# A change to a kernel

A Trainium2 kernel in raw Bass. Each change is traced through the code before it is run; then its result is given, and at the end why.

## The inputs

The reference program's inputs, by name, type and shape:

~~~text
x: float32 [8, 112, 256]
ctx_768: float32 [8, 375, 192]
g_xattn: float32 [1]
g_ffn: float32 [1]
L0_xattn_Wq: float32 [256, 256]
L0_xattn_bq: float32 [256]
L0_xattn_Wk: float32 [192, 256]
L0_xattn_bk: float32 [256]
L0_xattn_Wv: float32 [192, 256]
L0_xattn_bv: float32 [256]
L0_xattn_Wo: float32 [256, 256]
L0_xattn_bo: float32 [256]
L0_ffn_wg: float32 [256, 8]
L0_ffn_W: float32 [8, 256, 256]
L0_ffn_b: float32 [8, 256]
~~~

## The kernel

This version passes the check below. Parts that the changes do not touch are left out, as marked.

~~~python
from contextlib import ExitStack
import concourse.bass as bass
from concourse import mybir
F32 = mybir.dt.float32
BF16 = mybir.dt.bfloat16
I32 = mybir.dt.int32
ALU = mybir.AluOpType
ACT = mybir.ActivationFunctionType
AX = mybir.AxisListType
B, NQ, D = 8, 112, 256
NK, DC = 375, 192
H, HD = 16, 16
E, CAP = 8, 112
SLOTS = E * CAP
EPS = 1e-5
SCALE = HD ** -0.5
KC = DC // 2
CHUNKS = [(0, 128), (128, 128), (256, NK - 256)]
NCH = len(CHUNKS)
G = H // 4
UNITS = G * NCH
QC = NK
KQ = NK + NQ
K_PART = (0, 0, 0, 1, 1, 2)
Q_PART = (0, 1, 2, 0, 1, 0)
PROD = HD * len(K_PART)
FAR = 4096
RING = 3
AT_K1, AT_Q1, AT_SPLIT1 = (1, 2), (3, 4), 5
FIRST_HEADS = 1
AT_V2, AT_V2E = (6, 7), 9
AT_MAXT = 10
AT_ROUTE = 3
EARLY = 3
LAST = B - 1
ROW = 2 * D + 2
X1, GATE, TOKEN = D, 2 * D, 2 * D + 1
def heads_of(unit):
    at = 2 * (unit - FIRST_HEADS)
    return range(max(at, 0), min(at + 2, H))
def build(nc, x, ctxT, gx, gf, wq, bq, wk, wv, wo, bo, wg, wT, be, out):
    slots = nc.dram_tensor("slots", (SLOTS, ROW), F32).ap()
    out_rows = out.rearrange("b n d -> (b n) d")
    with ExitStack() as stack:
        def sb(name, shape, dt=F32):
            return stack.enter_context(nc.sbuf_tensor(name, shape, dt))
        def sem(name):
            return stack.enter_context(nc.semaphore(name))
# ... lines 49 to 52 left out
        wo_sb = sb("wo_sb", [128, 2, D])
        bo_sb = sb("bo_sb", [NQ, D])
        tbo = sb("tbo", [NQ, D])
        wg_sb = sb("wg_sb", [128, 2, E])
        wT_sb = sb("wT_sb", [128, E, 2, D])
        be_sb = sb("be_sb", [NQ, E, D])
        gate_sb = sb("gate_sb", [NQ, 2])
        tanh_sb = sb("tanh_sb", [NQ, 2])
        ident = sb("ident", [128, 128])
        ones_row = sb("ones_row", [1, NQ])
        k_pad = sb("k_pad", [128, NK], BF16)
        half = sb("half", [NQ, B])
        before = sb("before", [NQ, NQ], BF16)
        every = sb("every", [NQ, NQ], BF16)
        expert_no = sb("expert_no", [NQ, B, E])
        x_sb = sb("x_sb", [NQ, B, D])
        rows = sb("rows", [NQ, B, ROW])
# ... lines 70 to 79 left out
        q6 = sb("q6", [128, RING, H, NQ], BF16)
        v_sb = sb("v_sb", [128, RING, NCH, H, 32])
        nmax = sb("nmax", [NQ, H])
        mparts = sb("mparts", [H, 3, NQ], BF16)
        mrest = sb("mrest", [H, NQ])
        prob = sb("prob", [128, 2, 4 * NQ])
        pvT = sb("pvT", [128, NQ * G])
        rden = sb("rden", [128, NQ * G // 32])
        onT = sb("onT", [128, NQ * 2])
        onorm = sb("onorm", [128, 2, NQ])
        st2 = sb("st2", [NQ, B, 6])
        mv2 = sb("mv2", [NQ, B, 2])
        ve2 = sb("ve2", [NQ, B])
        rs2 = sb("rs2", [NQ, B])
        x2T = sb("x2T", [128, B, 2, NQ])
# ... lines 95 to 98 left out
        maskb = sb("maskb", [NQ, B, E], BF16)
        shifted = sb("shifted", [NQ, B, E])
        expd = sb("expd", [NQ, B, E])
# ... lines 102 to 110 left out
        sc = [stack.enter_context(nc.psum_tensor(f"sc{i}", [128, 512], F32)) for i in range(2)]
        stp = [stack.enter_context(nc.psum_tensor(f"stp{i}", [128, 512], F32)) for i in range(2)]
        pj = [stack.enter_context(nc.psum_tensor(f"pj{i}", [128, 512], F32)) for i in range(2)]
        pv = stack.enter_context(nc.psum_tensor("pv", [128, 512], F32))
        misc = stack.enter_context(nc.psum_tensor("misc", [128, 512], F32))
# ... lines 116 to 126 left out
        s_ident = sem("identity_ready")
# ... lines 128 to 133 left out
        s_rstd = sem("rstd_ready")
# ... lines 135 to 147 left out
        s_ve = sem("v_ready")
        s_sc = sem("scores_in_psum")
        s_max = sem("max_taken")
        s_mT = sem("maxT_in_psum")
        s_mh = sem("max_hi_ready")
        s_mp = sem("max_parts_ready")
        s_mrow = sem("max_rows_laid")
        s_st = sem("scoresT_in_psum")
        s_p = sem("probs_ready")
        s_pv = sem("pv_in_psum")
        s_on = sem("normalised")
        s_op = sem("wo_product_in_psum")
        s_x1 = sem("x1_ready")
        s_outx = sem("x1_in_out")
        s_xn2 = sem("xn2_ready")
        s_wg = sem("wg_loaded")
        s_wT = sem("experts_loaded")
        s_x2T = sem("x2T_in_psum")
        s_x2Te = sem("x2T_ready")
# ... lines 167 to 170 left out
        s_shift = sem("shifted_ready")
        s_exp = sem("router_exp_ready")
        s_place = sem("places_in_psum")
        s_slot = sem("slots_ready")
# ... lines 175 to 182 left out
        s_be = sem("expert_biases_loaded")
# ... lines 184 to 188 left out
            def __init__(self):
                self.n = {}
# ... lines 191 to 199 left out
        def turns(eng, seen, step):
            for t in range(2):
                step(t, t)
            settle(eng, seen)
            with eng.Fori(0, (B - 2) // RING) as i:
                for k in range(RING):
                    step(2 + k, 2 + k + RING * i)
                settle(eng, seen)
            for t in range(B, B + 2):
                step(t, t)
        def front(t):
            return t < B
        def maxima(t):
            return 1 <= t <= B
        def attention(t):
            return t >= 2
        block = stack.enter_context(nc.Block())
        @block.sync
        def _(sp):
# ... lines 219 to 228 left out
            def lay_rows(b, part):
                laid = s_k60 if b == 0 else s_k6
                sp.wait_ge(s_parts, seen(s_parts))
                for j in range(len(K_PART)):
                    at = slice(HD * j, HD * (j + 1))
                    if K_PART[j] == part:
                        sp.dma_start(k6[at, b % RING, :, :],
                                     parts[:, b % RING, part, :, 0:NK]).then_inc(laid, 16)
                    if Q_PART[j] == part:
                        sp.dma_start(q6[at, b % RING, :, :],
                                     parts[:, b % RING, part, :, QC:KQ]).then_inc(laid, 16)
            def step(t, tb):
                if 2 <= t < B:
                    sp.dma_start(ctx_sb[0:KC, t % RING, :, :],
                                 ctx_b[:, bass.ds(tb, 1), :, :]).then_inc(s_ctx, 16)
                if maxima(t):
                    lay_rows(t - 1, 1)
                    lay_rows(t - 1, 2)
                if front(t):
                    lay_rows(t, 0)
                if t == B:
                    sp.wait_ge(s_empty, seen(s_empty))
                    sp.dma_start(slots.rearrange("(e c) d -> c e d", e=E), xin[:, :, :])\
                      .then_inc(s_cleared, 16)
            turns(sp, seen, step)
            out_v = out.rearrange("b n d -> n b d")
            for lo, hi in ((0, LAST), (LAST, B)):
                sp.wait_ge(s_x1, seen(s_x1))
                sp.dma_start(out_v[:, lo:hi, :], rows[:, lo:hi, X1:X1 + D]).then_inc(s_outx, 16)
            sp.wait_ge(s_scat, seen(s_scat, 16 * B))
            for e in range(E):
                sp.dma_start(xin[:, e, :], slots[e * CAP:(e + 1) * CAP, :]).then_inc(s_xin[e], 16)
        @block.tensor
        def _(pe):
            seen = Seen()
            pe.wait_ge(s_ident, seen(s_ident, 3))
            def turn_xn(lo, hi, bank):
                for b in range(lo, hi):
                    pe.wait_ge(s_xn, seen(s_xn))
                    for c in range(2):
                        at = (2 * (b - lo) + c) * NQ
                        mm = pe.transpose(bank[:, at:at + NQ], xn[:, b, c * 128:(c + 1) * 128],
                                          ident[0:NQ, 0:NQ])
                mm.then_inc(s_xnT, 1)
# ... lines 273 to 294 left out
            def project_kq(t, tb, m):
                for c in range(2):
                    project_k(t, m, c)
                for c in range(2):
                    project_q(t, tb, m, c)
# ... lines 300 to 307 left out
            def scores(b3, h):
                pe.wait_ge(s_max, seen(s_max))
                pe.matmul(sc[h % 2][0:NQ, 0:NK], q6[0:PROD, b3, h, :], k6[0:PROD, b3, h, :],
                          start=True, stop=True).then_inc(s_sc, 1)
            def scores_T(b3, n):
                g, c = divmod(n, NCH)
                k0, kn = CHUNKS[c]
                for j in range(4):
                    h = 4 * g + j
                    mm = pe.matmul(stp[n % 2][0:kn, j * NQ:(j + 1) * NQ],
                                   k6[:, b3, h, k0:k0 + kn], q6[:, b3, h, :], start=True, stop=True)
                mm.then_inc(s_st, 1)
            def probs_v(b3, n):
                g, c = divmod(n, NCH)
                kn = CHUNKS[c][1]
                pe.wait_ge(s_p, seen(s_p))
                for j in range(4):
                    mm = pe.matmul(pv[32 * j:32 * j + 32, g * NQ:(g + 1) * NQ],
                                   v_sb[0:kn, b3, c, 4 * g + j, :],
                                   prob[0:kn, n % 2, j * NQ:(j + 1) * NQ],
                                   start=(c == 0), stop=(c == NCH - 1), tile_position=(0, 32 * j))
                if n == UNITS - 1:
                    mm.then_inc(s_pv, 1)
            def turn_xn2(b):
                pe.wait_ge(s_xn2, seen(s_xn2))
                for c in range(2):
                    mm = pe.transpose(sc[b % 2][:, c * NQ:(c + 1) * NQ],
                                      rows[:, b, c * 128:(c + 1) * 128], ident[0:NQ, 0:NQ])
                mm.then_inc(s_x2T, 1)
            def logits(b):
                pe.wait_ge(s_x2Te, seen(s_x2Te))
                for c in range(2):
                    mm = pe.matmul(pj[0][0:NQ, b * E:(b + 1) * E], x2T[:, b, c, :], wg_sb[:, c, :],
                                   start=(c == 0), stop=(c == 1))
                if b >= LAST - 1:
                    mm.then_inc(s_lg, 1)
            def places(lo, hi):
                pe.wait_ge(s_mask, seen(s_mask))
                for b in range(hi - 1):
                    at = max(lo, b + 1)
                    pe.matmul(pj[1][0:NQ, (at - lo) * E:(hi - lo) * E], every[:, :],
                              maskb[:, b:b + 1, :].to_broadcast([NQ, hi - at, E]),
                              start=(b == 0), stop=False, skip_group_check=True)
                pe.matmul(pj[1][0:NQ, 0:(hi - lo) * E], before[:, :], maskb[:, lo:hi, :],
                          start=False, stop=True, skip_group_check=True).then_inc(s_place, 1)
            def lead_in(t, tb):
                project_kq(t, tb, 1)
                if t == 0:
                    pe.wait_ge(s_wv, seen(s_wv, 16))
                for n in (2, 0, 1):
                    for c in range(2):
                        project_v(t, n, c)
                if t == 0:
                    turn_xn(1, 3, sc[0])
                    pe.wait_ge(s_ident, seen(s_ident))
                else:
                    turn_xn(3, 5, sc[1])
                    turn_xn(5, 7, misc)
                    turn_xn(7, 8, sc[0])
                    pe.wait_ge(s_xnTe, seen(s_xnTe, 3))
            def step(t, tb):
                if t == B:
                    pe.wait_ge(s_ve, seen(s_ve, 2))
                if t == B + 1:
                    pe.wait_ge(s_wg, seen(s_wg, 16))
                    pe.wait_ge(s_tri, seen(s_tri, 2))
                for n in range(UNITS):
                    if front(t) and n == 0:
                        project_kq(t, tb, 0)
                    if t < 2 and n == 0:
                        lead_in(t, tb)
                    if attention(t):
                        if n == 0:
                            pe.wait_ge(s_mrow, seen(s_mrow, 48))
                        scores_T((t - 2) % RING, n)
                    if maxima(t):
                        if n == FIRST_HEADS:
                            laid = s_k60 if t == 1 else s_k6
                            pe.wait_ge(laid, seen(laid, 16 * 2 * len(K_PART)))
                        for h in heads_of(n)[0:1]:
                            scores((t - 1) % RING, h)
                    if 2 <= t < B:
                        if n in AT_K1:
                            project_k(t, 1, AT_K1.index(n))
                        if n in AT_Q1:
                            project_q(t, tb, 1, AT_Q1.index(n))
                        if n in AT_V2:
                            project_v(t, 2, AT_V2.index(n))
                    if maxima(t):
                        for h in heads_of(n)[1:2]:
                            scores((t - 1) % RING, h)
                    if maxima(t) and n == AT_MAXT:
                        pe.wait_ge(s_max, seen(s_max, 0) + 2)
                        pe.transpose(misc[0:H, 0:NQ], nmax[:, :], ident[0:NQ, 0:NQ])\
                          .then_inc(s_mT, 1)
                    if attention(t) and n > 0:
                        probs_v((t - 2) % RING, n - 1)
                    if t == B + 1 and AT_ROUTE <= n < AT_ROUTE + LAST:
                        turn_xn2(n - AT_ROUTE)
                    if t == B + 1 and AT_ROUTE < n <= AT_ROUTE + LAST:
                        logits(n - AT_ROUTE - 1)
                if attention(t):
                    probs_v((t - 2) % RING, UNITS - 1)
                if 2 <= t < B:
                    for n in range(2):
                        for c in range(2):
                            project_v(t, n, c)
                if t == 1:
                    pe.wait_ge(s_wo, seen(s_wo, 16))
                    pe.wait_ge(s_pad, seen(s_pad, 17))
                    pe.wait_ge(s_vones, seen(s_vones))
                if t == B + 1:
                    places(0, LAST)
                if attention(t):
                    pe.wait_ge(s_on, seen(s_on))
                    for g in range(2):
                        mm = pe.matmul(misc[0:NQ, 0:D], onorm[:, g, :], wo_sb[:, g, :],
                                       start=(g == 0), stop=(g == 1))
                    mm.then_inc(s_op, 1)
            pe.wait_ge(s_wk, seen(s_wk, 16))
            turns(pe, seen, step)
            turn_xn2(LAST)
            logits(LAST)
            places(LAST, B)
            banks = (pj[0], pj[1], stp[0], stp[1])
            def product(e):
                pe.wait_ge(s_xinTe, seen(s_xinTe))
                if e >= len(banks):
                    pe.wait_ge(s_yb, e - len(banks) + 1)
                for c in range(2):
                    mm = pe.matmul(banks[e % len(banks)][0:CAP, 0:D], xinT[:, e, c, :],
                                   wT_sb[:, e, c, :], start=(c == 0), stop=(c == 1))
                mm.then_inc(s_y, 1)
# ... lines 441 to 451 left out
        def _(act):
# ... lines 453 to 464 left out
            def leave(dst, src, signal):
                nc.scalar.activation(dst, src, ACT.Copy).then_inc(signal, 1)
            def leave_hi(t, m):
                act.wait_ge(s_kq, seen(s_kq))
                leave(parts[:, t % RING, 0, m, :], pj[m][:, 0:KQ], s_hi)
# ... lines 470 to 479 left out
            def leave_v01(t):
                act.wait_ge(s_v, seen(s_v))
                leave(v_sb[:, t % RING, 0:2, :, 0:HD],
                      (stp if t < 2 else pj)[0][:, :].rearrange("p (c h d) -> p c h d", c=2, h=H), s_ve)
            XN_TURNS = (((1, 3, sc[0]),), ((3, 5, sc[1]), (5, 7, misc), (7, 8, sc[0])))
            def step(t, tb):
                for n in range(UNITS):
                    if t == 0 and n == 0:
                        act.wait_ge(s_xnT, seen(s_xnT))
                        leave(xnT[:, 0, :, :].rearrange("p c n -> p (c n)"), misc[:, 0:2 * NQ], s_xnTe)
                    if front(t) and n == 0:
                        leave_hi(t, 0)
                    if attention(t):
                        act.wait_ge(s_st, seen(s_st))
                        kn = CHUNKS[n % NCH][1]
                        nc.scalar.activation(prob[0:kn, n % 2, :], stp[n % 2][0:kn, 0:4 * NQ],
                                             ACT.Exp, scale=SCALE).then_inc(s_p, 1)
                    if front(t) and n == 0:
                        copy_mid(t, 0)
                    if 2 <= t < B:
                        if n == AT_Q1[1]:
                            leave_hi(t, 1)
                        if n == AT_SPLIT1:
                            copy_mid(t, 1)
                        if n == AT_V2E:
                            leave_v2(t)
                    if t < 2 and n == 0:
                        leave_hi(t, 1)
                        copy_mid(t, 1)
                        leave_v2(t)
                        leave_v01(t)
                        for lo, hi, bank in XN_TURNS[t]:
                            act.wait_ge(s_xnT, seen(s_xnT))
                            leave(xnT[:, lo:hi, :, :].rearrange("p b c n -> p (b c n)"),
                                  bank[:, 0:2 * (hi - lo) * NQ], s_xnTe)
                    if maxima(t) and n == AT_MAXT:
                        act.wait_ge(s_mT, seen(s_mT))
                        leave(mparts[:, 0, :], misc[0:H, 0:NQ], s_mh)
                    if t == B + 1 and AT_ROUTE <= n < AT_ROUTE + LAST:
                        b = n - AT_ROUTE
                        act.wait_ge(s_x2T, seen(s_x2T))
                        leave(x2T[:, b, :, :].rearrange("p c n -> p (c n)"), sc[b % 2][:, 0:2 * NQ],
                              s_x2Te)
                if maxima(t):
                    act.wait_ge(s_mp, seen(s_mp))
                    for j in range(3):
                        act.dma_start(q6[PROD + j:PROD + j + 1, (t - 1) % RING, :, :],
                                      mparts[:, j, :]).then_inc(s_mrow, 16)
                if 2 <= t < B:
                    leave_v01(t)
                if t == B:
                    act.dma_start(wg_sb[:, :, :], wg.rearrange("c p e -> p c e")).then_inc(s_wg, 16)
                    act.dma_start(wT_sb[:, :, :, :], wT.rearrange("e c p f -> p e c f"))\
                       .then_inc(s_wT, 16)
                    act.dma_start(be_sb[:, :, :], be.partition_broadcast(NQ)).then_inc(s_be, 16)
            def router_exp(lo, hi):
                act.wait_ge(s_shift, seen(s_shift))
                nc.scalar.activation(expd[:, lo:hi, :], shifted[:, lo:hi, :], ACT.Exp)\
                    .then_inc(s_exp, 1)
            turns(act, seen, step)
            router_exp(0, LAST)
            act.wait_ge(s_x2T, seen(s_x2T))
            leave(x2T[:, LAST, :, :].rearrange("p c n -> p (c n)"), sc[LAST % 2][:, 0:2 * NQ], s_x2Te)
            router_exp(LAST, B)
            for e in range(E):
                act.wait_ge(s_xinT, seen(s_xinT))
                leave(xinT[:, e, :, :].rearrange("p c n -> p (c n)"), sc[e % 2][:, 0:2 * CAP], s_xinTe)
        @block.vector
        def _(dve):
            seen = Seen()
            def link(ins):
                ins.then_inc(s_chain, 1)
                dve.wait_ge(s_chain, seen(s_chain))
            def statistics(lo, hi):
                for b in range(lo, hi):
                    link(nc.vector.bn_stats(st1[:, b, :], x_sb[:, b, :]))
                for b in range(lo, hi):
                    ins = nc.vector.bn_aggr(mv1[:, b, :], st1[:, b, :])
                ins.then_inc(s_stat, 1)
            def normalise(lo, hi):
                dve.wait_ge(s_rstd, seen(s_rstd))
                for b in range(lo, hi):
                    nc.vector.tensor_scalar(xn[:, b, :], x_sb[:, b, :], mv1[:, b, 0:1], rs1[:, b:b + 1],
                                            ALU.subtract, ALU.mult).then_inc(s_xn, 1)
            def route(lo, hi):
                lg = pj[0][0:NQ, lo * E:hi * E].rearrange("p (b e) -> p b e", e=E)
                each = [NQ, hi - lo, E]
                dve.wait_ge(s_lg, seen(s_lg))
                link(nc.vector.tensor_reduce(lmax[:, lo:hi], lg, axis=AX.X, op=ALU.max))
                top = lmax[:, lo:hi].unsqueeze(2).to_broadcast(each)
                nc.vector.tensor_tensor(shifted[:, lo:hi, :], lg, top, ALU.subtract)\
                    .then_inc(s_shift, 1)
                link(nc.vector.tensor_tensor(hit[:, lo:hi, :], lg, top, ALU.is_equal))
                link(nc.vector.scalar_tensor_tensor(cand[:, lo:hi, :], hit[:, lo:hi, :], -float(E),
                                                    expert_no[:, lo:hi, :], ALU.mult, ALU.add))
                link(nc.vector.tensor_reduce(idx[:, lo:hi], cand[:, lo:hi, :], axis=AX.X, op=ALU.min))
                nc.vector.tensor_tensor(maskb[:, lo:hi, :], cand[:, lo:hi, :],
                                        idx[:, lo:hi].unsqueeze(2).to_broadcast(each), ALU.is_equal)\
                    .then_inc(s_mask, 1)
            def assign(lo, hi):
                dve.wait_ge(s_place, seen(s_place))
                before_me = pj[1][0:NQ, 0:(hi - lo) * E].rearrange("p (b e) -> p b e", e=E)
                link(nc.vector.tensor_tensor(own[:, lo:hi, :], before_me, maskb[:, lo:hi, :], ALU.mult))
                link(nc.vector.tensor_reduce(place[:, lo:hi], own[:, lo:hi, :], axis=AX.X, op=ALU.add))
                link(nc.vector.tensor_scalar(kept[:, lo:hi], place[:, lo:hi], float(CAP), None,
                                             ALU.is_lt))
                link(nc.vector.scalar_tensor_tensor(slotf[:, lo:hi], idx[:, lo:hi], float(CAP),
                                                    place[:, lo:hi], ALU.mult, ALU.add))
                link(nc.vector.scalar_tensor_tensor(slot2[:, lo:hi], kept[:, lo:hi], -float(FAR),
                                                    slotf[:, lo:hi], ALU.mult, ALU.add))
                dve.wait_ge(s_exp, seen(s_exp))
                link(nc.vector.tensor_reduce(esum[:, lo:hi], expd[:, lo:hi, :], axis=AX.X, op=ALU.add))
                link(nc.vector.reciprocal(esum[:, lo:hi], esum[:, lo:hi]))
                nc.vector.tensor_scalar(rows[:, lo:hi, GATE], esum[:, lo:hi], tanh_sb[:, 1:2], None,
                                        ALU.mult)
                nc.vector.tensor_scalar(slot[:, lo:hi], slot2[:, lo:hi], float(FAR + E * CAP), None,
                                        ALU.add).then_inc(s_slot, 1)
            def statistics_2(lo, hi):
                for b in range(lo, hi):
                    ins = nc.vector.bn_aggr(mv2[:, b, :], st2[:, b, :])
                ins.then_inc(s_stat, 1)
            def normalise_2(lo, hi):
                dve.wait_ge(s_rstd, seen(s_rstd))
                for b in range(lo, hi):
                    nc.vector.tensor_scalar(rows[:, b, 0:D], rows[:, b, X1:X1 + D], mv2[:, b, 0:1],
                                            rs2[:, b:b + 1], ALU.subtract, ALU.mult).then_inc(s_xn2, 1)
            nc.vector.memset(ctx_sb[KC:128, 0, :, :], 1.0).then_inc(s_ident, 1)
            nc.vector.memset(ones_row[:, :], 1.0).then_inc(s_ident, 1)
            dve.sem_inc(s_max, 2)
            dve.wait_ge(s_x, seen(s_x, 16))
            statistics(0, 1)
            normalise(0, 1)
            def split(t, m):
                dve.wait_ge(s_hi, seen(s_hi))
                if t > 0 and m == 0:
                    dve.wait_ge(s_lo, seen(s_lo))
                nc.vector.tensor_tensor(rest[:, m, :], pj[m][:, 0:KQ],
                                        parts[:, t % RING, 0, m, :], ALU.subtract)\
                    .then_inc(s_rest, 1)
            def step(t, tb):
                if t == B + 1:
                    dve.drain().then_inc(s_x1, 1)
                    statistics_2(0, LAST)
                    normalise_2(0, LAST)
                for n in range(UNITS):
                    if maxima(t):
                        for h in heads_of(n):
                            dve.wait_ge(s_sc, seen(s_sc))
                            nc.vector.tensor_reduce(nmax[:, h:h + 1], sc[h % 2][0:NQ, 0:NK], axis=AX.X,
                                                    op=ALU.max, negate=True).then_inc(s_max, 1)
# ... lines 630 to 636 left out
                    if t == 0 and n == 0:
                        dve.drain().then_inc(s_first, 1)
                        normalise(1, 3)
                        statistics(3, B)
                        normalise(3, B)
                    if maxima(t) and n == AT_MAXT:
                        dve.wait_ge(s_mh, seen(s_mh))
                        link(nc.vector.tensor_tensor(mrest[:, :], misc[0:H, 0:NQ], mparts[:, 0, :],
                                                     ALU.subtract))
                        link(nc.vector.tensor_copy(mparts[:, 1, :], mrest[:, :]))
                        nc.vector.tensor_tensor(mparts[:, 2, :], mrest[:, :], mparts[:, 1, :],
                                                ALU.subtract).then_inc(s_mp, 1)
                if t == 0:
                    dve.wait_ge(s_tanh, seen(s_tanh))
# ... lines 651 to 653 left out
                if t == 1:
                    dve.wait_ge(s_xbo, seen(s_xbo))
                    dve.wait_ge(s_eno, seen(s_eno))
                if t == B + 1:
                    route(0, LAST)
                if attention(t):
                    dve.wait_ge(s_pv, seen(s_pv))
                    blocks = NQ * G // 32
                    turned = pvT[:, :].rearrange("p (k i) -> p k i", i=32)
# ... lines 663 to 668 left out
                                  .to_broadcast([128, 2, blocks // 2, HD]), ALU.mult))
                    nc.vector.transpose(onorm[:, :, :].rearrange("p g n -> p (g n)"), onT[:, :])\
                        .then_inc(s_on, 1)
                if t == B + 1:
                    assign(0, LAST)
                if attention(t):
                    dve.wait_ge(s_op, seen(s_op))
                    tok = bass.ds(tb - 2, 1)
                    link(nc.vector.scalar_tensor_tensor(rows[:, tok, X1:X1 + D], misc[0:NQ, 0:D],
                                                        tanh_sb[:, 0:1], x_sb[:, tok, :],
                                                        ALU.mult, ALU.add))
                    link(nc.vector.bn_stats(st2[:, tok, :], rows[:, tok, X1:X1 + D]))
            turns(dve, seen, step)
            statistics_2(LAST, B)
            dve.drain().then_inc(s_x1, 1)
            normalise_2(LAST, B)
            route(LAST, B)
            assign(LAST, B)
            dve.wait_ge(s_be, seen(s_be, 16))
            banks = (pj[0], pj[1], stp[0], stp[1])
            for e in range(E):
                dve.wait_ge(s_y, seen(s_y))
                nc.vector.tensor_tensor(yb[:, e, :], banks[e % 4][0:CAP, 0:D], be_sb[:, e, :], ALU.add)\
                    .then_inc(s_yb, 1)
# ... lines 693 to 697 left out
        def _(pool):
            seen = Seen()
            def link(ins):
                ins.then_inc(s_pchain, 1)
                pool.wait_ge(s_pchain, seen(s_pchain))
            def rstd(ve, mv, rs, lo, hi):
                pool.wait_ge(s_stat, seen(s_stat))
                link(nc.gpsimd.tensor_scalar(ve[:, lo:hi], mv[:, lo:hi, 1], EPS, None, ALU.add))
                nc.gpsimd.tensor_tensor(rs[:, lo:hi], ve[:, lo:hi], half[:, lo:hi], ALU.pow)\
                    .then_inc(s_rstd, 1)
            def scatter(lo, hi):
                for b in range(lo, hi):
                    nc.gpsimd.indirect_dma_start(
                        slots, bass.IndirectOffsetOnAxis(ap=slot[:, b:b + 1], axis=0), rows[:, b, :],
                        None, bounds_check=SLOTS - 1, oob_is_err=False).then_inc(s_scat, 16)
            link(nc.gpsimd.memset(ident[:, :], 0.0))
            nc.gpsimd.affine_select(out=ident[:, :], in_=ident[:, :], compare_op=ALU.not_equal,
                                    fill=1.0, base=0, pattern=[[-1, 128]],
                                    channel_multiplier=1).then_inc(s_ident, 1)
            link(nc.gpsimd.memset(half[:, :], -0.5))
            link(nc.gpsimd.memset(k_pad[PROD:128, :], 0.0))
            link(nc.gpsimd.memset(k_pad[PROD:PROD + 3, :], 1.0))
            pool.sem_inc(s_kpad, 1)
            rstd(ve1, mv1, rs1, 0, 1)
# ... lines 722 to 725 left out
            def constants():
                nc.gpsimd.memset(v_sb[:, :, :, :, HD:32], 1.0).then_inc(s_vones, 1)
                link(nc.gpsimd.memset(xin[:, :, :], 0.0))
                nc.gpsimd.iota(xin[:, :, TOKEN].bitcast(I32), pattern=[[0, E]], base=FAR,
                               channel_multiplier=0).then_inc(s_empty, 1)
                nc.gpsimd.iota(rows[:, :, TOKEN].bitcast(I32), pattern=[[NQ, B]], base=0,
                               channel_multiplier=1)
                nc.gpsimd.memset(every[:, :], 1.0).then_inc(s_tri, 1)
                link(nc.gpsimd.memset(before[:, :], 1.0))
                nc.gpsimd.affine_select(out=before[:, :], in_=before[:, :], compare_op=ALU.is_gt,
                                        fill=0.0, base=0, pattern=[[1, NQ]],
                                        channel_multiplier=-1).then_inc(s_tri, 1)
                nc.gpsimd.iota(expert_no[:, :, :], pattern=[[0, B], [1, E]], base=0,
                               channel_multiplier=0, allow_small_or_imprecise_dtypes=True)\
                    .then_inc(s_eno, 1)
            def step(t, tb):
                if front(t):
                    for m in range(2):
                        pool.wait_ge(s_mid, seen(s_mid))
                        if m == 1:
                            pool.sem_inc(s_parts, 1)
                        ins = nc.gpsimd.tensor_tensor(parts[:, t % RING, 2, m, :], rest[:, m, :],
                                                      parts[:, t % RING, 1, m, :], ALU.subtract)
                        if m == 0:
                            link(ins)
                            pool.sem_inc(s_lo, 1)
                        if t == 0 and m == 0:
                            rstd(ve1, mv1, rs1, 1, 3)
                    ins.then_inc(s_parts, 1)
                if t == 0:
                    rstd(ve1, mv1, rs1, 3, B)
                    pool.wait_ge(s_tbo, seen(s_tbo))
                    nc.gpsimd.tensor_tensor(x_sb[:, :, :], x_sb[:, :, :],
                                            tbo[:, :].unsqueeze(1).to_broadcast([NQ, B, D]),
                                            ALU.add).then_inc(s_xbo, 1)
                    constants()
                if t == B + 1:
                    rstd(ve2, mv2, rs2, 0, LAST)
            turns(pool, seen, step)
            pool.wait_ge(s_slot, seen(s_slot))
            pool.wait_ge(s_cleared, seen(s_cleared, 16))
            scatter(0, EARLY)
            rstd(ve2, mv2, rs2, LAST, B)
            scatter(EARLY, LAST)
            pool.wait_ge(s_slot, seen(s_slot))
            scatter(LAST, B)
            pool.wait_ge(s_outx, seen(s_outx, 32))
            for e in range(E):
                pool.wait_ge(s_res, seen(s_res))
                nc.gpsimd.indirect_dma_start(
                    out_rows, bass.IndirectOffsetOnAxis(
# ... lines 777 to 779 left out
def kernel(x, ctx_768, g_xattn, g_ffn, L0_xattn_Wq, L0_xattn_bq, L0_xattn_Wk, L0_xattn_bk,
# ... lines 781 to 784 left out
    def by_dim(w):
        w = np.asarray(w)
        lead = w.shape[:-1]
        return w.reshape(*lead, H // 2, 2, HD).transpose(*range(len(lead)), -2, -1, -3).reshape(*lead, D)
# ... lines 789 to 809 left out
    args = [nc.dram_tensor(n, a.shape, mybir.dt.from_np(a.dtype), kind="ExternalInput").ap()
            for n, a in arrays.items()]
    args.append(nc.dram_tensor("out", (B, NQ, D), F32, kind="ExternalOutput").ap())
# ... lines 813 to 815 left out
~~~

## The check

Each version is built for the chip and then run in the instruction-level simulator with its race detector on. The run must end, and the outputs must be finite and agree with the reference within bounds. A version can fail by a data race, a semaphore race, a deadlock, NaN or inf, wrong values, a read of memory that it has not written, or a refusal by the build. The simulator fills memory that was never written with NaN and refuses most reads of bytes that still belong to an earlier tile.

## Change 1, to the kernel above

~~~diff
--- before.py
+++ after.py
@@ -30,9 +30,9 @@
 FIRST_HEADS = 1
 AT_V2, AT_V2E = (6, 7), 9
 AT_MAXT = 10
-AT_ROUTE = 3
-EARLY = 3
-LAST = B - 1
+ROUTED = ((0, B - 2), (B - 2, B - 1), (B - 1, B))
+AT_NORM2, AT_TURN2 = 2, 3
+AT_X1, AT_ASSIGN, AT_NORM6, AT_TURN6, AT_ROUTE6, AT_PLACES6 = 1, 2, 3, 5, 7, 8
 ROW = 2 * D + 2
 X1, GATE, TOKEN = D, 2 * D, 2 * D + 1
 def heads_of(unit):
@@ -59,6 +59,7 @@
         gate_sb = sb("gate_sb", [NQ, 2])
         tanh_sb = sb("tanh_sb", [NQ, 2])
         ident = sb("ident", [128, 128])
+        ident_b = sb("ident_b", [NQ, NQ], BF16)
         ones_row = sb("ones_row", [1, NQ])
         k_pad = sb("k_pad", [128, NK], BF16)
         half = sb("half", [NQ, B])
@@ -80,8 +81,9 @@
         q6 = sb("q6", [128, RING, H, NQ], BF16)
         v_sb = sb("v_sb", [128, RING, NCH, H, 32])
         nmax = sb("nmax", [NQ, H])
-        mparts = sb("mparts", [H, 3, NQ], BF16)
-        mrest = sb("mrest", [H, NQ])
+        mrest = sb("mrest", [NQ, H])
+        mparts = sb("mparts", [NQ, 3, H], BF16)
+        mrows = sb("mrows", [3 * H, NQ], BF16)
         prob = sb("prob", [128, 2, 4 * NQ])
         pvT = sb("pvT", [128, NQ * G])
         rden = sb("rden", [128, NQ * G // 32])
@@ -148,9 +150,10 @@
         s_ve = sem("v_ready")
         s_sc = sem("scores_in_psum")
         s_max = sem("max_taken")
-        s_mT = sem("maxT_in_psum")
-        s_mh = sem("max_hi_ready")
         s_mp = sem("max_parts_ready")
+        s_mT = sem("max_parts_in_psum")
+        s_mrows = sem("max_rows_ready")
+        s_identv = sem("identity_for_dve")
         s_mrow = sem("max_rows_laid")
         s_st = sem("scoresT_in_psum")
         s_p = sem("probs_ready")
@@ -246,13 +249,13 @@
                     lay_rows(t - 1, 2)
                 if front(t):
                     lay_rows(t, 0)
-                if t == B:
+                if t == 1:
                     sp.wait_ge(s_empty, seen(s_empty))
                     sp.dma_start(slots.rearrange("(e c) d -> c e d", e=E), xin[:, :, :])\
                       .then_inc(s_cleared, 16)
             turns(sp, seen, step)
             out_v = out.rearrange("b n d -> n b d")
-            for lo, hi in ((0, LAST), (LAST, B)):
+            for lo, hi in ROUTED:
                 sp.wait_ge(s_x1, seen(s_x1))
                 sp.dma_start(out_v[:, lo:hi, :], rows[:, lo:hi, X1:X1 + D]).then_inc(s_outx, 16)
             sp.wait_ge(s_scat, seen(s_scat, 16 * B))
@@ -261,7 +264,7 @@
         @block.tensor
         def _(pe):
             seen = Seen()
-            pe.wait_ge(s_ident, seen(s_ident, 3))
+            pe.wait_ge(s_ident, seen(s_ident, 4))
             def turn_xn(lo, hi, bank):
                 for b in range(lo, hi):
                     pe.wait_ge(s_xn, seen(s_xn))
@@ -331,7 +334,7 @@
             def turn_xn2(b):
                 pe.wait_ge(s_xn2, seen(s_xn2))
                 for c in range(2):
-                    mm = pe.transpose(sc[b % 2][:, c * NQ:(c + 1) * NQ],
+                    mm = pe.transpose(pj[1][:, c * NQ:(c + 1) * NQ],
                                       rows[:, b, c * 128:(c + 1) * 128], ident[0:NQ, 0:NQ])
                 mm.then_inc(s_x2T, 1)
             def logits(b):
@@ -339,16 +342,16 @@
                 for c in range(2):
                     mm = pe.matmul(pj[0][0:NQ, b * E:(b + 1) * E], x2T[:, b, c, :], wg_sb[:, c, :],
                                    start=(c == 0), stop=(c == 1))
-                if b >= LAST - 1:
+                if b + 1 in (ROUTED[0][1], ROUTED[1][1], ROUTED[2][1]):
                     mm.then_inc(s_lg, 1)
             def places(lo, hi):
                 pe.wait_ge(s_mask, seen(s_mask))
                 for b in range(hi - 1):
                     at = max(lo, b + 1)
-                    pe.matmul(pj[1][0:NQ, (at - lo) * E:(hi - lo) * E], every[:, :],
+                    pe.matmul(sc[1][0:NQ, (at - lo) * E:(hi - lo) * E], every[:, :],
                               maskb[:, b:b + 1, :].to_broadcast([NQ, hi - at, E]),
                               start=(b == 0), stop=False, skip_group_check=True)
-                pe.matmul(pj[1][0:NQ, 0:(hi - lo) * E], before[:, :], maskb[:, lo:hi, :],
+                pe.matmul(sc[1][0:NQ, 0:(hi - lo) * E], before[:, :], maskb[:, lo:hi, :],
                           start=False, stop=True, skip_group_check=True).then_inc(s_place, 1)
             def lead_in(t, tb):
                 project_kq(t, tb, 1)
@@ -365,10 +368,15 @@
                     turn_xn(5, 7, misc)
                     turn_xn(7, 8, sc[0])
                     pe.wait_ge(s_xnTe, seen(s_xnTe, 3))
+            def through_wo():
+                pe.wait_ge(s_on, seen(s_on))
+                for g in range(2):
+                    mm = pe.matmul(misc[0:NQ, 0:D], onorm[:, g, :], wo_sb[:, g, :],
+                                   start=(g == 0), stop=(g == 1))
+                mm.then_inc(s_op, 1)
             def step(t, tb):
                 if t == B:
                     pe.wait_ge(s_ve, seen(s_ve, 2))
-                if t == B + 1:
                     pe.wait_ge(s_wg, seen(s_wg, 16))
                     pe.wait_ge(s_tri, seen(s_tri, 2))
                 for n in range(UNITS):
@@ -378,7 +386,7 @@
                         lead_in(t, tb)
                     if attention(t):
                         if n == 0:
-                            pe.wait_ge(s_mrow, seen(s_mrow, 48))
+                            pe.wait_ge(s_mrow, seen(s_mrow, 16))
                         scores_T((t - 2) % RING, n)
                     if maxima(t):
                         if n == FIRST_HEADS:
@@ -397,15 +405,27 @@
                         for h in heads_of(n)[1:2]:
                             scores((t - 1) % RING, h)
                     if maxima(t) and n == AT_MAXT:
-                        pe.wait_ge(s_max, seen(s_max, 0) + 2)
-                        pe.transpose(misc[0:H, 0:NQ], nmax[:, :], ident[0:NQ, 0:NQ])\
-                          .then_inc(s_mT, 1)
+                        pe.wait_ge(s_mp, seen(s_mp))
+                        pe.matmul(sc[0][0:3 * H, 0:NQ], mparts[:, :, :].rearrange("p j h -> p (j h)"),
+                                  ident_b[:, :], start=True, stop=True).then_inc(s_mT, 1)
                     if attention(t) and n > 0:
                         probs_v((t - 2) % RING, n - 1)
-                    if t == B + 1 and AT_ROUTE <= n < AT_ROUTE + LAST:
-                        turn_xn2(n - AT_ROUTE)
-                    if t == B + 1 and AT_ROUTE < n <= AT_ROUTE + LAST:
-                        logits(n - AT_ROUTE - 1)
+                    if t == B:
+                        if AT_TURN2 <= n < AT_TURN2 + B - 2:
+                            turn_xn2(n - AT_TURN2)
+                        if AT_TURN2 < n <= AT_TURN2 + B - 2:
+                            logits(n - AT_TURN2 - 1)
+                    if t == B + 1:
+                        if n == AT_X1:
+                            through_wo()
+                        if n == AT_ASSIGN:
+                            places(*ROUTED[0])
+                        if n == AT_TURN6:
+                            turn_xn2(B - 2)
+                        if n == AT_TURN6 + 1:
+                            logits(B - 2)
+                        if n == AT_PLACES6:
+                            places(*ROUTED[1])
                 if attention(t):
                     probs_v((t - 2) % RING, UNITS - 1)
                 if 2 <= t < B:
@@ -416,19 +436,13 @@
                     pe.wait_ge(s_wo, seen(s_wo, 16))
                     pe.wait_ge(s_pad, seen(s_pad, 17))
                     pe.wait_ge(s_vones, seen(s_vones))
-                if t == B + 1:
-                    places(0, LAST)
-                if attention(t):
-                    pe.wait_ge(s_on, seen(s_on))
-                    for g in range(2):
-                        mm = pe.matmul(misc[0:NQ, 0:D], onorm[:, g, :], wo_sb[:, g, :],
-                                       start=(g == 0), stop=(g == 1))
-                    mm.then_inc(s_op, 1)
+                if attention(t) and t != B:
+                    through_wo()
             pe.wait_ge(s_wk, seen(s_wk, 16))
             turns(pe, seen, step)
-            turn_xn2(LAST)
-            logits(LAST)
-            places(LAST, B)
+            turn_xn2(B - 1)
+            logits(B - 1)
+            places(*ROUTED[2])
             banks = (pj[0], pj[1], stp[0], stp[1])
             def product(e):
                 pe.wait_ge(s_xinTe, seen(s_xinTe))
@@ -481,6 +495,13 @@
                 act.wait_ge(s_v, seen(s_v))
                 leave(v_sb[:, t % RING, 0:2, :, 0:HD],
                       (stp if t < 2 else pj)[0][:, :].rearrange("p (c h d) -> p c h d", c=2, h=H), s_ve)
+            def leave_x2T(b):
+                act.wait_ge(s_x2T, seen(s_x2T))
+                leave(x2T[:, b, :, :].rearrange("p c n -> p (c n)"), pj[1][:, 0:2 * NQ], s_x2Te)
+            def router_exp(lo, hi):
+                act.wait_ge(s_shift, seen(s_shift))
+                nc.scalar.activation(expd[:, lo:hi, :], shifted[:, lo:hi, :], ACT.Exp)\
+                    .then_inc(s_exp, 1)
             XN_TURNS = (((1, 3, sc[0]),), ((3, 5, sc[1]), (5, 7, misc), (7, 8, sc[0])))
             def step(t, tb):
                 for n in range(UNITS):
@@ -512,35 +533,31 @@
                             act.wait_ge(s_xnT, seen(s_xnT))
                             leave(xnT[:, lo:hi, :, :].rearrange("p b c n -> p (b c n)"),
                                   bank[:, 0:2 * (hi - lo) * NQ], s_xnTe)
+                    if t == 1 and n == 0:
+                        act.dma_start(wg_sb[:, :, :], wg.rearrange("c p e -> p c e")).then_inc(s_wg, 16)
+                        act.dma_start(wT_sb[:, :, :, :], wT.rearrange("e c p f -> p e c f"))\
+                           .then_inc(s_wT, 16)
+                        act.dma_start(be_sb[:, :, :], be.partition_broadcast(NQ)).then_inc(s_be, 16)
                     if maxima(t) and n == AT_MAXT:
                         act.wait_ge(s_mT, seen(s_mT))
-                        leave(mparts[:, 0, :], misc[0:H, 0:NQ], s_mh)
-                    if t == B + 1 and AT_ROUTE <= n < AT_ROUTE + LAST:
-                        b = n - AT_ROUTE
-                        act.wait_ge(s_x2T, seen(s_x2T))
-                        leave(x2T[:, b, :, :].rearrange("p c n -> p (c n)"), sc[b % 2][:, 0:2 * NQ],
-                              s_x2Te)
+                        leave(mrows[:, :], sc[0][0:3 * H, 0:NQ], s_mrows)
+                    if t == B and AT_TURN2 <= n < AT_TURN2 + B - 2:
+                        leave_x2T(n - AT_TURN2)
+                    if t == B + 1 and n == AT_ASSIGN - 1:
+                        router_exp(*ROUTED[0])
+                    if t == B + 1 and n == AT_TURN6:
+                        leave_x2T(B - 2)
+                    if t == B + 1 and n == AT_ROUTE6:
+                        router_exp(*ROUTED[1])
                 if maxima(t):
-                    act.wait_ge(s_mp, seen(s_mp))
-                    for j in range(3):
-                        act.dma_start(q6[PROD + j:PROD + j + 1, (t - 1) % RING, :, :],
-                                      mparts[:, j, :]).then_inc(s_mrow, 16)
+                    act.wait_ge(s_mrows, seen(s_mrows))
+                    act.dma_start(q6[PROD:PROD + 3, (t - 1) % RING, :, :],
+                                  mrows[:, :]).then_inc(s_mrow, 16)
                 if 2 <= t < B:
                     leave_v01(t)
-                if t == B:
-                    act.dma_start(wg_sb[:, :, :], wg.rearrange("c p e -> p c e")).then_inc(s_wg, 16)
-                    act.dma_start(wT_sb[:, :, :, :], wT.rearrange("e c p f -> p e c f"))\
-                       .then_inc(s_wT, 16)
-                    act.dma_start(be_sb[:, :, :], be.partition_broadcast(NQ)).then_inc(s_be, 16)
-            def router_exp(lo, hi):
-                act.wait_ge(s_shift, seen(s_shift))
-                nc.scalar.activation(expd[:, lo:hi, :], shifted[:, lo:hi, :], ACT.Exp)\
-                    .then_inc(s_exp, 1)
             turns(act, seen, step)
-            router_exp(0, LAST)
-            act.wait_ge(s_x2T, seen(s_x2T))
-            leave(x2T[:, LAST, :, :].rearrange("p c n -> p (c n)"), sc[LAST % 2][:, 0:2 * NQ], s_x2Te)
-            router_exp(LAST, B)
+            leave_x2T(B - 1)
+            router_exp(*ROUTED[2])
             for e in range(E):
                 act.wait_ge(s_xinT, seen(s_xinT))
                 leave(xinT[:, e, :, :].rearrange("p c n -> p (c n)"), sc[e % 2][:, 0:2 * CAP], s_xinTe)
@@ -578,7 +595,7 @@
                     .then_inc(s_mask, 1)
             def assign(lo, hi):
                 dve.wait_ge(s_place, seen(s_place))
-                before_me = pj[1][0:NQ, 0:(hi - lo) * E].rearrange("p (b e) -> p b e", e=E)
+                before_me = sc[1][0:NQ, 0:(hi - lo) * E].rearrange("p (b e) -> p b e", e=E)
                 link(nc.vector.tensor_tensor(own[:, lo:hi, :], before_me, maskb[:, lo:hi, :], ALU.mult))
                 link(nc.vector.tensor_reduce(place[:, lo:hi], own[:, lo:hi, :], axis=AX.X, op=ALU.add))
                 link(nc.vector.tensor_scalar(kept[:, lo:hi], place[:, lo:hi], float(CAP), None,
@@ -598,14 +615,23 @@
                 for b in range(lo, hi):
                     ins = nc.vector.bn_aggr(mv2[:, b, :], st2[:, b, :])
                 ins.then_inc(s_stat, 1)
-            def normalise_2(lo, hi):
-                dve.wait_ge(s_rstd, seen(s_rstd))
-                for b in range(lo, hi):
-                    nc.vector.tensor_scalar(rows[:, b, 0:D], rows[:, b, X1:X1 + D], mv2[:, b, 0:1],
-                                            rs2[:, b:b + 1], ALU.subtract, ALU.mult).then_inc(s_xn2, 1)
+            def normalise_2(b):
+                if b in (ROUTED[0][0], ROUTED[1][0], ROUTED[2][0]):
+                    dve.wait_ge(s_rstd, seen(s_rstd))
+                nc.vector.tensor_scalar(rows[:, b, 0:D], rows[:, b, X1:X1 + D], mv2[:, b, 0:1],
+                                        rs2[:, b:b + 1], ALU.subtract, ALU.mult).then_inc(s_xn2, 1)
+            def add_x(b):
+                dve.wait_ge(s_op, seen(s_op))
+                tok = bass.ds(b, 1)
+                link(nc.vector.scalar_tensor_tensor(rows[:, tok, X1:X1 + D], misc[0:NQ, 0:D],
+                                                    tanh_sb[:, 0:1], x_sb[:, tok, :],
+                                                    ALU.mult, ALU.add))
+                link(nc.vector.bn_stats(st2[:, tok, :], rows[:, tok, X1:X1 + D]))
             nc.vector.memset(ctx_sb[KC:128, 0, :, :], 1.0).then_inc(s_ident, 1)
             nc.vector.memset(ones_row[:, :], 1.0).then_inc(s_ident, 1)
             dve.sem_inc(s_max, 2)
+            dve.wait_ge(s_identv, seen(s_identv))
+            nc.vector.tensor_copy(ident_b[:, :], ident[0:NQ, 0:NQ]).then_inc(s_ident, 1)
             dve.wait_ge(s_x, seen(s_x, 16))
             statistics(0, 1)
             normalise(0, 1)
@@ -617,10 +643,9 @@
                                         parts[:, t % RING, 0, m, :], ALU.subtract)\
                     .then_inc(s_rest, 1)
             def step(t, tb):
-                if t == B + 1:
+                if t == B:
                     dve.drain().then_inc(s_x1, 1)
-                    statistics_2(0, LAST)
-                    normalise_2(0, LAST)
+                    statistics_2(*ROUTED[0])
                 for n in range(UNITS):
                     if maxima(t):
                         for h in heads_of(n):
@@ -639,9 +664,24 @@
                         normalise(1, 3)
                         statistics(3, B)
                         normalise(3, B)
+                    if t == B and AT_NORM2 <= n < AT_NORM2 + B - 2:
+                        normalise_2(n - AT_NORM2)
+                    if t == B + 1 and n == AT_X1:
+                        add_x(B - 2)
+                        dve.drain().then_inc(s_x1, 1)
+                        statistics_2(*ROUTED[1])
+                    if t == B + 1 and n == AT_ASSIGN:
+                        assign(*ROUTED[0])
+                    if t == B + 1 and n == AT_NORM6:
+                        normalise_2(B - 2)
+                    if t == B + 1 and n == AT_ROUTE6:
+                        route(*ROUTED[1])
+                    if t == B + 1 and n == AT_PLACES6:
+                        assign(*ROUTED[1])
                     if maxima(t) and n == AT_MAXT:
-                        dve.wait_ge(s_mh, seen(s_mh))
-                        link(nc.vector.tensor_tensor(mrest[:, :], misc[0:H, 0:NQ], mparts[:, 0, :],
+                        dve.drain()
+                        link(nc.vector.tensor_copy(mparts[:, 0, :], nmax[:, :]))
+                        link(nc.vector.tensor_tensor(mrest[:, :], nmax[:, :], mparts[:, 0, :],
                                                      ALU.subtract))
                         link(nc.vector.tensor_copy(mparts[:, 1, :], mrest[:, :]))
                         nc.vector.tensor_tensor(mparts[:, 2, :], mrest[:, :], mparts[:, 1, :],
@@ -654,8 +694,6 @@
                 if t == 1:
                     dve.wait_ge(s_xbo, seen(s_xbo))
                     dve.wait_ge(s_eno, seen(s_eno))
-                if t == B + 1:
-                    route(0, LAST)
                 if attention(t):
                     dve.wait_ge(s_pv, seen(s_pv))
                     blocks = NQ * G // 32
@@ -669,21 +707,16 @@
                                   .to_broadcast([128, 2, blocks // 2, HD]), ALU.mult))
                     nc.vector.transpose(onorm[:, :, :].rearrange("p g n -> p (g n)"), onT[:, :])\
                         .then_inc(s_on, 1)
-                if t == B + 1:
-                    assign(0, LAST)
-                if attention(t):
-                    dve.wait_ge(s_op, seen(s_op))
-                    tok = bass.ds(tb - 2, 1)
-                    link(nc.vector.scalar_tensor_tensor(rows[:, tok, X1:X1 + D], misc[0:NQ, 0:D],
-                                                        tanh_sb[:, 0:1], x_sb[:, tok, :],
-                                                        ALU.mult, ALU.add))
-                    link(nc.vector.bn_stats(st2[:, tok, :], rows[:, tok, X1:X1 + D]))
+                if t == B:
+                    route(*ROUTED[0])
+                elif attention(t):
+                    add_x(tb - 2)
             turns(dve, seen, step)
-            statistics_2(LAST, B)
+            statistics_2(*ROUTED[2])
             dve.drain().then_inc(s_x1, 1)
-            normalise_2(LAST, B)
-            route(LAST, B)
-            assign(LAST, B)
+            normalise_2(B - 1)
+            route(*ROUTED[2])
+            assign(*ROUTED[2])
             dve.wait_ge(s_be, seen(s_be, 16))
             banks = (pj[0], pj[1], stp[0], stp[1])
             for e in range(E):
@@ -715,6 +748,7 @@
                                     fill=1.0, base=0, pattern=[[-1, 128]],
                                     channel_multiplier=1).then_inc(s_ident, 1)
             link(nc.gpsimd.memset(half[:, :], -0.5))
+            pool.sem_inc(s_identv, 1)
             link(nc.gpsimd.memset(k_pad[PROD:128, :], 0.0))
             link(nc.gpsimd.memset(k_pad[PROD:PROD + 3, :], 1.0))
             pool.sem_inc(s_kpad, 1)
@@ -754,22 +788,23 @@
                     ins.then_inc(s_parts, 1)
                 if t == 0:
                     rstd(ve1, mv1, rs1, 3, B)
+                    constants()
                     pool.wait_ge(s_tbo, seen(s_tbo))
                     nc.gpsimd.tensor_tensor(x_sb[:, :, :], x_sb[:, :, :],
                                             tbo[:, :].unsqueeze(1).to_broadcast([NQ, B, D]),
                                             ALU.add).then_inc(s_xbo, 1)
-                    constants()
+                if t == B:
+                    rstd(ve2, mv2, rs2, *ROUTED[0])
                 if t == B + 1:
-                    rstd(ve2, mv2, rs2, 0, LAST)
+                    rstd(ve2, mv2, rs2, *ROUTED[1])
             turns(pool, seen, step)
-            pool.wait_ge(s_slot, seen(s_slot))
             pool.wait_ge(s_cleared, seen(s_cleared, 16))
-            scatter(0, EARLY)
-            rstd(ve2, mv2, rs2, LAST, B)
-            scatter(EARLY, LAST)
-            pool.wait_ge(s_slot, seen(s_slot))
-            scatter(LAST, B)
-            pool.wait_ge(s_outx, seen(s_outx, 32))
+            for n, (lo, hi) in enumerate(ROUTED):
+                if n == 2:
+                    rstd(ve2, mv2, rs2, lo, hi)
+                pool.wait_ge(s_slot, seen(s_slot))
+                scatter(lo, hi)
+            pool.wait_ge(s_outx, seen(s_outx, 48))
             for e in range(E):
                 pool.wait_ge(s_res, seen(s_res))
                 nc.gpsimd.indirect_dma_start(
~~~

### Trace

1. Diff in order.
- Constants: `ROUTED` = (0,6), (6,7), (7,8), plus unit numbers `AT_*`.
- New SBUF: `ident_b`, `mrows`; `mrest` and `mparts` reshaped. Semaphores: `s_mh` gone; `s_mrows` and `s_identv` new; `s_mp` and `s_mT` change roles.
- SP: slot clearing moves from t=8 to t=1; three `s_outx` DMAs.
- PE: `s_ident` count 4; `turn_xn2` goes from `sc[b % 2]` to `pj[1]`; `places` goes from `pj[1]` to `sc[1]`; `through_wo` split out; maxima transposed by a matmul into `sc[0]`; routing of tokens 0..5 moves to t=8.
- ACT: `leave_x2T` reads `pj[1]`; weight DMAs at t=1; one `s_mrow` DMA.
- DVE: `normalise_2(b)`, `add_x`, routing steps rearranged, `ident_b` copy.
- Pool: `s_identv`, `constants()` before the x+bias add, `rstd` split, scatter loop over `ROUTED`, wait of 48.

2. Space. `ident_b` adds 224 bytes a partition and `mrows` 224. `mparts` drops from 3·112·2 = 672 to 3·16·2 = 96, and `mrest` from 448 to 64. The total falls.

3. Is `ident_b` ready when PE reads it? Pool issues the `affine_select` of `ident`, then `link(memset half)`, whose wait needs all cores to finish that memset. Each core takes its share in order, so each has finished its share of `ident` first. Then comes `sem_inc(s_identv, 1)`, and DVE copies with `.then_inc(s_ident, 1)`. Four increments are printed: two memsets, the copy and Pool's. A further one, awaited in `lead_in`, lies in left-out lines. If it is on Pool after `rstd(ve1, ..., 0, 1)`, it follows `s_stat`, which DVE raises after the copy; on DVE later in the queue it also follows. Nothing printed contradicts the count.

4. Maxima path, t=1. DVE reduces heads 0..15 in units 1..8. At unit 10 it drains, which waits for the engine to go idle, and then builds three linked bf16 parts from `nmax` [112,16]. PE waits `s_mp` and multiplies the [112,48] stationary by `ident_b` [112,112] into `sc[0][0:48, 0:112]`, fp32. The shapes agree, and the identity product of bf16 values is exact. ACT copies to `mrows`, waits its own `s_mrows`, and the DMA maps row j·16+h to partition 96+j, head h. The counts match, 3·16·112 = 48·112; `lay_rows` has the same kind of unequal shapes, with partitions in dim 0 on both sides.

5. Can the next scores overwrite `sc[0]` while ACT reads it? Head 0 of t=2 waits for `s_max`, which does not cover ACT. However, at unit 0 of t=2 PE runs `pe.wait_ge(s_mrow, seen(s_mrow, 16))`, and that DMA follows ACT's copy. The same wait protects `mrows` from the next copy. The removed `seen(s_max, 0) + 2` wait is covered by `s_mp`, which DVE raises after all its reductions.

6. Early DMAs and constants. Pool reaches `s_empty` in t=0 and SP waits at t=1 after its row copies, so no cycle forms. Pool still waits for `s_cleared` 16 before scattering. `wg_sb`, `wT_sb` and `be_sb` have their own storage; PE waits `s_wg` 16 and `s_tri` 2 at t=8. `x_sb` is still changed only after `s_tbo`. How `settle` treats semaphores is left out.

7. First use of `pj[1]` by routing, t=8. PE waits `s_ve` 2 at the start of t=8, and `s_xn2` comes from DVE after its t=7 splits. The earlier readers of `pj[1]` are therefore finished; the bank choices inside `project_v` and `leave_v2` are left out.

8. Is the single bank enough from token to token? The earlier code alternated `sc[b % 2]`. The new write is `pe.transpose(pj[1][:, c * NQ:(c + 1) * NQ], ...)` for every b, with only `pe.wait_ge(s_xn2, seen(s_xn2))` in front. ACT reads `pj[1][:, 0:2 * NQ]` in `leave_x2T` and raises `s_x2Te`. On PE that semaphore is awaited only in `logits(b)`.
- Unit 3: PE runs `scores_T(3)`, scores 4 and 5, and `probs_v(2)`. It then runs `turn_xn2(0)`, which raises `s_x2T`.
- Unit 4: PE runs `scores_T(4)`, scores 6 and 7, and `probs_v(3)`. It then runs `turn_xn2(1)`, writing `pj[1]` again, and only afterwards `logits(0)`, which waits for ACT's copy of token 0.
The wait that would protect the bank is issued after the overwrite.

9. Does another wait in unit 4 order that write behind ACT's read?
- `probs_v(3)` waits `s_p` for Exp(3). On ACT, unit 3 is Exp(3) first and `leave_x2T(0)` after it, so this wait does not cover the copy.
- `scores` waits `s_max`, raised by DVE alone, whose reductions wait for PE's `s_sc`.
- `turn_xn2(1)` waits for the second `s_xn2`, from `normalise_2(1)` in DVE unit 3. DVE needs `s_rstd` from Pool and `s_sc` from PE, with no ACT dependence after `leave_x2T(0)`.
- `scores_T` has no wait.
No chain exists. PE writes columns 0..223 of bank `pj[1]` while ACT may be reading those columns. The Trainium skill's PSUM page says that two engines on one bank and quadrant are not arbitrated and raise a collision.

10. Middle and last trips. At unit 6, `turn_xn2(3)` precedes `logits(2)`; `logits(1)` in unit 5 only proved that token 1 was copied. At unit 8, `turn_xn2(5)` precedes `logits(4)`. Five pairs are unordered. The one-behind placement of `logits` is sound with two banks, not with one. For token 6, `logits(5)` ran in unit 9 of t=8, so that write is covered; token 7 follows `logits(6)`.

11. The rest of t=9. `through_wo` for token 6 runs at unit 1, DVE's `add_x(6)` waits `s_op`, and `onorm` is rewritten only afterwards. `places(0,6)` needs `s_mask` from the end of t=8; ACT's `router_exp` at unit 1 feeds `assign` at unit 2. The second `places` in `sc[1]` comes after `logits(6)`, whose input was normalised after the first `assign` read that bank. Three `s_slot` and three `s_outx` sets match their waits. No deadlock appears.

12. Ranking. The unordered PE write against the ACT read of `pj[1]`, first at unit 4 of t=8, is in the instruction order itself and is independent of data. Wrong values could follow from it, but the race detector should meet the access pair first. The forecast is a data race in that PSUM bank.

Verdict before the run: it fails with a data race (chance of passing: 4 in 100).

### Result

The version failed with a data race.

~~~text
PsumBankConflict: PSUM bank conflict (core 0): PE WRITE(pj1) and the earlier Activation READ(pj1) both use PSUM bank 5, partitions 0-31, and nothing orders them: the earlier instruction is Activation instruction #154 and engine PE is only synchronized with Activation instructions through #153.
Prior Instruction I-1462 : ACT Activation wait:S[x2T_in_psum]>=1 out=[dt.float32@x2T_set:[[1792, 128], [1, 224]]] in=[dt.float32@pj1_set:[[512, 128], [1, 224]], 0, 1, 0] func=ActivationFunctionType.Copy  update:S[x2T_ready]++1
Current Instruction I-931 :  PE Matmult wait:S[xn2_ready]>=2 out=[dt.float32@pj1_set:[[512, 128], [1, 112]]] in=[dt.float32@ident_set:[[128, 112], [1, 112]], dt.float32@rows_set+514:[[4112, 112], [1, 128]]] start_tensor_calc=True stop_tensor_calc=True is_transpose=True tile_size=(128, 128) tile_position=(0, 0) 
~~~

## Trying a fix

Steps 8 to 10 found it: the message names pj1, bank 5, the Activation read I-1462 and the PE write I-931 with xn2_ready >= 2, which is `turn_xn2(1)` ahead of `logits(0)`. PE must take `s_x2Te` before each next transpose, so `logits` goes first. The same slip stands on `pv`: `probs_v` at t=9 precedes `through_wo`'s `s_on`.

~~~diff
--- before.py
+++ after.py
@@ -409,14 +409,14 @@
                         pe.matmul(sc[0][0:3 * H, 0:NQ], mparts[:, :, :].rearrange("p j h -> p (j h)"),
                                   ident_b[:, :], start=True, stop=True).then_inc(s_mT, 1)
+                    if t == B + 1 and n == AT_X1:
+                        through_wo()
                     if attention(t) and n > 0:
                         probs_v((t - 2) % RING, n - 1)
                     if t == B:
+                        if AT_TURN2 < n <= AT_TURN2 + B - 2:
+                            logits(n - AT_TURN2 - 1)
                         if AT_TURN2 <= n < AT_TURN2 + B - 2:
                             turn_xn2(n - AT_TURN2)
-                        if AT_TURN2 < n <= AT_TURN2 + B - 2:
-                            logits(n - AT_TURN2 - 1)
                     if t == B + 1:
-                        if n == AT_X1:
-                            through_wo()
                         if n == AT_ASSIGN:
                             places(*ROUTED[0])
~~~

Each `logits` now waits for ACT's copy before the next transpose writes `pj[1]`, and `through_wo` waits `s_on` before `pv` is rewritten at t=9. All semaphore counts and the space stay the same. Neither wait closes a cycle: ACT copies in the unit before, and `s_on` needs only the finished t=8 products. The remaining risk is another unordered pair in the last trip or the left-out tail, which the first failure never reached; it looks small. Chance of passing: 83 in 100.

The patched version passed the check.

The run confirms that the patched version passes; it was not run on a chip. The `logits` hunk cures the `pj[1]` race and gives up only the overlap of the next transpose with ACT's copy. The `through_wo()` hunk makes `probs_v` for unit 0 of t=9 wait for `s_on` as well. No run tested the `through_wo()` hunk alone. DVE's read of `pv` is in left-out lines, so that slip is likely, not shown.

## Why change 1 failed

The deciding rule, from the message and the Trainium skill's PSUM page, is that two engines on one bank and quadrant need an order. In the kernel before the change, `sc[b % 2]` alternated banks, so a bank was rewritten two units later, after `logits(b)` had waited for its copy. The page says the hardware does not arbitrate but raises `PSUM_COLLISION`, with wrong reads. A chip run would therefore be harmed whenever the two overlap; not run.

The trace in hindsight. The forecast was right. Steps 8 and 9 decided it, down to unit 4 and Exp(3) as the last ACT instruction covered.

Step 11 missed a likely second race: at t=9, unit 1, `probs_v` for unit 0 writes `pv` before `through_wo()` waits `s_on`, the wait that used to follow DVE's use of `pv` for token 6. DVE's read lies in left-out lines and no run shows this pair. The patched version moves `through_wo()` ahead of `probs_v`.

Steps 3, 6 and 7 left parts open on omitted lines. The failing run's message does not settle those doubts; the patched version passed with those lines as they were.

To carry over. When alternating PSUM banks are merged into one, check that the next write is ordered after the previous copy out, by a wait of PE's own or through another engine. A wait issued after the write does not do it. When a block holding a wait is moved later, check what else that wait protected.
